# A change to a kernel

A Trainium2 kernel in raw Bass. Each change is traced through the code before it is run; then its result is given, and at the end why.

## The inputs

From the reference program:

~~~python
kernel_name = 'mk_prb_d1_jaxref_r4_eef77a'
_drawn_inputs = setup_inputs
def setup_inputs(seed: int=0):
    np.random.seed(seed)
    _w = jnp.asarray
    def _L0_attn_setup():
        import jax, jax.numpy as jnp
        import numpy as np
        B, T, D, H = (2, 512, 256, 16)
        DH = D // H
        ROPE_BASE = 10000.0
        def _rope(Xh, cos, sin):
            x0 = Xh[..., 0::2]
            x1 = Xh[..., 1::2]
            r0 = cos * x0 - sin * x1
            r1 = sin * x0 + cos * x1
            return jnp.stack((r0, r1), axis=-1).reshape(Xh.shape)
        key = jax.random.key(seed)
        ks = jax.random.split(key, 5)
        s = 1.0 / np.sqrt(D)
        return {'X': jax.random.normal(ks[0], (B, T, D), dtype=jnp.float32), 'W_q': jax.random.normal(ks[1], (D, D), dtype=jnp.float32) * s, 'W_k': jax.random.normal(ks[2], (D, D), dtype=jnp.float32) * s, 'W_v': jax.random.normal(ks[3], (D, D), dtype=jnp.float32) * s, 'W_o': jax.random.normal(ks[4], (D, D), dtype=jnp.float32) * s}
    _L0_attn_in = _L0_attn_setup()
    def _L0_ffn_setup():
        import jax, jax.numpy as jnp
        import numpy as np
        FP8_E4M3_MAX = 448.0
        def fake_quant_fp8(t):
            amax = jnp.max(jnp.abs(t))
            scale = FP8_E4M3_MAX / jnp.maximum(amax, 1e-12)
            q = (t * scale).astype(jnp.float8_e4m3fn).astype(jnp.float32)
            return q / scale
        key = jax.random.key(seed)
        k1, k2, k3 = jax.random.split(key, 3)
        d_in, d_out = (256, 256)
        x = jax.random.normal(k1, (4, 2048, d_in), dtype=jnp.float32)
        weight = jax.random.normal(k2, (d_out, d_in), dtype=jnp.float32) * (1.0 / np.sqrt(d_in))
        bias = jax.random.normal(k3, (d_out,), dtype=jnp.float32) * 0.01
        return {'x': x, 'weight': weight, 'bias': bias}
    _L0_ffn_in = _L0_ffn_setup()
    _d = {'L0_attn_X': _L0_attn_in['X'], 'L0_attn_W_q': _L0_attn_in['W_q'], 'L0_attn_W_k': _L0_attn_in['W_k'], 'L0_attn_W_v': _L0_attn_in['W_v'], 'L0_attn_W_o': _L0_attn_in['W_o'], 'L0_ffn_weight': _L0_ffn_in['weight'], 'L0_ffn_bias': _L0_ffn_in['bias']}
    _x0 = _d['L0_attn_X']
    _d['L0_attn_X'] = jax.random.normal(jax.random.fold_in(jax.random.key(seed), 1), (8, 512, 256), dtype=_x0.dtype)
    del _x0
    return _d
def setup_inputs(seed=0):
    import zlib
    import numpy as np
    out = dict(_drawn_inputs(seed))
    spreads = {}
    factors = {'L0_ffn_bias': 8.0}
    for name, (base, spread) in spreads.items():
        noise = np.random.default_rng([zlib.crc32(name.encode()), seed]).standard_normal(out[name].shape)
        drawn = base * np.exp(spread * noise) if base else spread * noise
        out[name] = jnp.asarray(drawn.astype(out[name].dtype))
    for name, factor in factors.items():
        out[name] = (out[name] * factor).astype(out[name].dtype)
    return out
~~~

## The kernel

This version passes the check below. Parts that the changes do not touch are left out, as marked.

~~~python
from contextlib import ExitStack
import numpy as np
import concourse.bass as bass
from concourse import mybir
F32 = mybir.dt.float32
BF16 = mybir.dt.bfloat16
U32 = mybir.dt.uint32
ALU = mybir.AluOpType
ACT = mybir.ActivationFunctionType
AX = mybir.AxisListType
P = 128
NB, T, D = 8, 512, 256
H, DH = 16, 16
J = DH // 2
NQ = T // P
NC = D // P
HG = 4
NG = H // HG
SLOTS = 5 * NG
PAIR = 2 * T
SCALE = float(DH) ** -0.5
EPS = 1e-5
# ... lines 23 to 26 left out
ROWS = 6 * DH
SHIFT = 2
# ... lines 29 to 33 left out
MISC = [(0, "mt", 1), (0, "qk", 0), (1, "v", 0), (2, "qk", 1), (4, "v", 1), (4, "o", 0),
        (5, "qk", 2), (6, "o", 1), (7, "qk", 3), (8, "o", 2), (8, "o", 3), (10, "at", 0), (11, "mt", 0),
        (12, "fin", 0), (13, "at", 1), (14, "fin", 1), (15, "at", 2), (16, "fin", 2), (17, "at", 3),
        (19, "fin", 3)]
SHARED_BANK = {(kind, k): i % 2 for i, (_, kind, k) in enumerate(MISC)}
HALVES = 2 * SLOTS
ST_BANK = [i % 3 for i in range(HALVES - 1)] + [1]
ST_BEFORE = [max(j for j in range(-HALVES, i) if ST_BANK[j % HALVES] == ST_BANK[i]) for i in range(HALVES)]
# ... lines 42 to 51 stand in the diff
    if u < 4:
        return [(2 * (u - 2) + half, 3, 0), (2 * (u - 2) + half, 1, P)]
    return [(2 * half + i, 2, 2 * P * i) for i in range(2)]
def attention_ffn_block(nc, x, wq, wk, wv, wo, wf, bias, cos, sin, out):
    with ExitStack() as ctx:
        def sb(name, shape, dt=F32):
            return ctx.enter_context(nc.sbuf_tensor(name, shape, dt))
        def pb(name, shape):
            return ctx.enter_context(nc.psum_tensor(name, shape, F32))
        def sem(name):
            return ctx.enter_context(nc.semaphore(name))
        wq_sb = sb("wq_sb", [P, NC, 2, P])
        wk_sb = sb("wk_sb", [P, NC, 2, P])
        wv_sb = sb("wv_sb", [P, NC, D])
        wo_sb = sb("wo_sb", [P, NC, D])
        wf_sb = sb("wf_sb", [P, NC, D])
        wf_q = sb("wf_q", [P, NC, D], BF16)
        bias_sb = sb("bias_sb", [P, D])
        cos_sb = sb("cos_sb", [P, T])
        sin_sb = sb("sin_sb", [P, T])
        ident = sb("ident", [P, P])
        ones2 = sb("ones2", [2, P])
        causal = sb("causal", [P, T])
        xnT = sb("xnT", [P, NC, NB * T])
        xn_v = sb("xn_v", [P, NC, T])
        q_st = sb("q_st", [P, 2, H, T], BF16)
        k_st = sb("k_st", [P, 2, H, T], BF16)
        v_sb = sb("v_sb", [P, NQ, H, 2 * DH])
        prob = [sb(f"prob{u}", [P, PAIR]) for u in range(5)]
        heads = sb("heads", [P, NG, T])
        prod = sb("prod", [P, 4, T])
        rot = sb("rot", [P, 2, T])
        rem = sb("rem", [P, 2, T])
        parts = sb("parts", [P, 2, 3, 2, T], BF16)
        scratch = sb("scratch", [P, 2, T], BF16)
        rowmax = sb("rowmax", [P, H * NQ])
        shift = sb("shift", [H * NQ // 2, SHIFT, P], BF16)
        rden = sb("rden", [P, H])
        attn = sb("attn", [P, NQ, D])
        attnT = sb("attnT", [P, 2, NC, P])
        x_res = sb("x_res", [P, NQ, D])
# ... lines 93 to 102 stand in the diff
        amax_d = sb("amax_d", [2, 2])
        amax_b = sb("amax_b", [P, 2])
        inv = sb("inv", [P, 2])
        scale = sb("scale", [P, 2])
        unscale = sb("unscale", [P, 2])
        both = sb("both", [P, 1])
        x_all = q_st[:, :, :, :].rearrange("p a h t -> p (a h t)").bitcast(F32).rearrange(
            "p (b n d) -> p b n d", b=NB, n=NQ)
        xn = [prob[i][:, :].rearrange("p (n d) -> p n d", n=NQ) for i in range(2)]
        qv = sb("qv", [P, NC * T])
        qe = sb("qe", [P, NC * T])
        st_ps = [pb(f"st_ps{i}", [P, T]) for i in range(3)]
        s_ps = [pb(f"s_ps{i}", [P, T]) for i in range(2)]
        o_ps = pb("o_ps", [P, T])
        m_ps = [pb(f"m_ps{i}", [P, T]) for i in range(2)]
        shared = {(kind, k): m_ps[bank] for (kind, k), bank in SHARED_BANK.items()}
# ... lines 119 to 124 stand in the diff
        res_in = sem("res_in")
        parts_out = sem("parts_out")
        stack_in = [sem(f"stack_in{g}") for g in range(NG)]
        shift_out = [sem(f"shift_out{i}") for i in range(2)]
        shift_in = [sem(f"shift_in{i}") for i in range(2)]
        y_out = sem("y_out")
# ... lines 131 to 137 stand in the diff
        xn_turned = sem("xn_turned")
        xnT_copied = sem("xnT_copied")
# ... lines 140 to 145 stand in the diff
        pv_done = sem("pv_done")
        exp_done = sem("exp_done")
        max_done = sem("max_done")
        roped = sem("roped")
# ... lines 150 to 160 left out
        agg_begun = sem("agg_begun")
        rotated = sem("rotated")
        hi_done = sem("hi_done")
        rem_done = sem("rem_done")
        mid_done = sem("mid_done")
        low_done = sem("low_done")
# ... lines 167 to 172 left out
        reader = {"qk": (roped, 4), "v": (v_copied, 2), "o": (normed, 4), "at": (at_copied, 4),
                  "fin": (fin_done, 4), "mt": (shift_done, 2)}
        ahead = {"qk": (2,) * 4, "v": (0,) * 2, "o": (-1,) * 4, "at": (-1,) * 4, "fin": (-1,) * 4, "mt": (1, 0)}
        def work(stages):
            stage_of = {2: 1, 1: 2, 0: 3, -1: 4}
            return [(s, kind, k) for s, kind, k in MISC if stage_of[ahead[kind][k]] in stages]
        block = ctx.enter_context(nc.Block())
# ... lines 180 to 186 stand in the diff
            with eng.Fori(0, (LOOP[1] - LOOP[0]) // 2) as i:
                iteration(2 * i + LOOP[0], 0, every, every)
                iteration(2 * i + LOOP[0] + 1, 1, every, every)
            iteration(6, 0, {2, 3, 4}, every)
            iteration(7, 1, {3, 4}, {2, 3, 4})
# ... lines 192 to 213 stand in the diff
                if 4 in stages:
                    wait_past(eng, y_out, 16 * (b - 1))
                    eng.dma_start(x_res[:, :, :], x[bass.ds(b - 1, 1)].rearrange("a (n p) d -> p (a n) d", p=P))\
                       .then_inc(res_in, 16)
                if 3 in stages and 2 in stages:
# ... lines 219 to 251 stand in the diff
                row = 0
                for run_ in runs:
                    rows = DH * len(run_)
                    eng.dma_start(dst[row:row + rows, par, h0:h0 + HG, :],
                                  src[DH * run_[0]:DH * run_[0] + rows, h0:h0 + HG, :]).then_inc(stack_in[g], 16)
                    row += rows
            def shift_rows(n, par, half_):
                eng.wait_ge(shift_done, 2 * n + half_ + 1)
                eng.dma_start(shift_dram[half_].rearrange("t a n -> a t n"), shift[:, :, :])\
                   .then_inc(shift_out[half_], 16)
                eng.wait_ge(shift_out[half_], 16 * (n + 1))
                h0 = half_ * (H // 2)
# ... lines 264 to 288 stand in the diff
                    u = s % 5
                    if u < 2:
                        ap, pat = prob[u].rearrange("p (h q) -> p h q", h=2)[:, :, 0:P], [[0, 2], [1, P]]
                    elif u < 4:
# ... lines 293 to 295 left out
                        ap, pat = prob[u].rearrange("p (h q) -> p h q", h=4)[:, :, 0:P], [[0, 4], [1, P]]
                    eng.wait_ge(exp_done, HALVES * b + 2 * (s + 1))
# ... lines 298 to 326 stand in the diff
                            eng.tensor_tensor(x_res[:, :, :], x_res[:, :, :],
                                              bias_sb[:, None, :].to_broadcast([P, NQ, D]), ALU.add)\
                               .then_inc(res_done, 1)
                        if s == 4:
                            eng.wait_ge(qc_done, b)
                            eng.tensor_tensor(qv[:, :], qv[:, :], qe[:, :], ALU.add).then_inc(qw_done, 1)
                        if s == 5:
                            eng.wait_ge(qw_done, b)
# ... lines 335 to 389 stand in the diff
            eng.wait_ge(wquant, 5)
            eng.tensor_scalar(scale[:, :], inv[:, :], FP8_MAX, None, ALU.mult).then_inc(wquant, 1)
# ... lines 392 to 413 stand in the diff
                    eng.wait_ge(s_full, BANKS * (b + 1) + f + 1)
                    if f == 0:
                        wait_past(eng, full["mt"], 2 * b + 1)
                    if f == BANKS // 2:
                        wait_past(eng, full["mt"], 2 * b + 2)
                    eng.sem_inc(max_begun)
                    for h, qb, col in MAX_BANKS[m]:
                        e = (2 * pair + h) * NQ + qb
                        w = P * (qb + 1)
# ... lines 423 to 438 stand in the diff
                    eng.wait_ge(full["o"], 4 * (b - 1) + qb + 1)
                    wait_past(eng, normed, 4 * (b - 1) + qb)
                    eng.reciprocal(rden[:, :, None], o[:, :, DH:DH + 1]).then_inc(recip_done, 1)
                    eng.wait_ge(recip_done, 4 * (b - 1) + qb + 1)
                    if qb == 0:
                        wait_past(eng, full["at"], 4 * (b - 1))
                    eng.tensor_tensor(attn[:, qb, :].rearrange("p (h w) -> p h w", h=H), o[:, :, 0:DH],
                                      rden[:, :, None].to_broadcast([P, H, DH]), ALU.mult).then_inc(normed, 1)
                def finish(qb):
                    bank = shared["fin", qb]
                    eng.wait_ge(full["fin"], 4 * (b - 1) + qb + 1)
# ... lines 450 to 454 left out
                def split_max(i):
                    bank = shared["mt", i]
# ... lines 457 to 459 left out
                    eng.wait_ge(full["mt"], c + 1)
                    wait_past(eng, shift_out[1 - i], 16 * (n + i))
                    eng.tensor_scalar(shift[:, 0, :], bank[0:rows, 0:P], -1.0, None, ALU.mult).then_inc(shift_hi, 1)
                    eng.wait_ge(shift_hi, c + 1)
                    eng.scalar_tensor_tensor(out=shift[:, 1, :], in0=bank[0:rows, 0:P], scalar=-1.0,
                                             in1=shift[:, 0, :], op0=ALU.mult, op1=ALU.subtract)\
                       .then_inc(shift_done, 1)
                for s in range(SLOTS):
                    if 2 in stages:
# ... lines 469 to 475 stand in the diff
                        eng.wait_ge(qv_done, b)
                        eng.tensor_scalar(qe[:, :].bitcast(U32), qv[:, :].bitcast(U32), 0x7F800000, None,
                                          ALU.bitwise_and).then_inc(qe_done, 1)
                    if s == 3 and 4 in stages:
                        eng.wait_ge(qe_done, b)
                        eng.tensor_scalar(qe[:, :], qe[:, :], 2.0 ** -6, 1.5 * 2.0 ** 20, ALU.max, ALU.mult)\
                           .then_inc(qc_done, 1)
# ... lines 483 to 505 stand in the diff
                        eng.wait_ge(pv_done, 12 * b + 3 * (g - 1) + (1, 1, 2, 2, 3)[u])
                    for half in range(2):
                        eng.wait_ge(st_full, 2 * (SLOTS * b + s) + half + 1)
                        eng.activation(prob[u][:, half * T:(half + 1) * T], st_ps[ST_BANK[2 * s + half]][:, :],
                                       ACT.Exp, scale=SCALE).then_inc(exp_done, 1)
                def copy_v(i):
                    bank = shared["v", i]
                    eng.wait_ge(full["v"], 2 * b + i + 1)
                    if i == 0:
                        wait_past(eng, pv_done, 12 * b)
                    eng.copy(v_sb[:, 2 * i:2 * i + 2, :, 0:DH],
                             bank[:, :].rearrange("p (k h w) -> p k h w", k=2, h=H)).then_inc(v_copied, 1)
                def copy_heads(bb, g):
                    eng.wait_ge(pv_done, 12 * bb + 3 * (g + 1))
                    if g == 0:
                        wait_past(eng, full["o"], 4 * bb)
                    eng.copy(heads[:, g, :], o_ps[:, :]).then_inc(heads_copied, 1)
                def copy_at(qb):
                    bank = shared["at", qb]
                    eng.wait_ge(full["at"], 4 * (b - 1) + qb + 1)
                    wait_past(eng, full["fin"], 4 * (b - 1) + max(qb - 1, 0))
                    eng.copy(attnT[:, qb % 2, :, :], bank[:, 0:D].rearrange("p (c n) -> p c n", c=NC))\
                       .then_inc(at_copied, 1)
                for s in range(SLOTS):
                    if 3 in stages:
                        exp(s)
                    if 4 in stages and s == 0:
                        wait_past(eng, xq_done, b - 1)
                        eng.mul(qv[:, :].rearrange("p (c t) -> p c t", c=NC),
                                xnT[:, :, bass.ds((b - 1) * T, T)], scale[:, 0:1]).then_inc(qv_done, 1)
                    if 4 in stages and s == 2:
                        copy_heads(b - 1, NG - 1)
                    for slot, kind, k in work(stages):
                        if slot == s and kind in ("v", "at"):
                            {"v": copy_v, "at": copy_at}[kind](k)
                    if 3 in stages and s in (7, 12, 17):
# ... lines 542 to 570 stand in the diff
                def scores(s):
                    g, u = divmod(s, 5)
                    if u == 0 and g % 2 == 0:
                        eng.wait_ge(shift_in[g // 2], 16 * (b + 1))
                    for half in range(2):
                        i = 2 * s + half
                        wait_past(eng, exp_done, HALVES * b + ST_BEFORE[i] + 1)
                        for j, kb, col in unit_parts(u, half):
                            h = g * HG + j
                            mm = eng.matmul(st_ps[ST_BANK[i]][:, col:col + T - kb * P],
                                            k_st[0:ROWS + SHIFT, par, h, kb * P:(kb + 1) * P],
                                            q_st[0:ROWS + SHIFT, par, h, kb * P:T], start=True, stop=True)
                        mm.then_inc(st_full, 1)
                        if half == 0 and 2 in stages:
                            scores_for_max(2 * s)
                def scores_for_max(f):
                    pair, m = divmod(f, len(MAX_BANKS))
                    if f % (BANKS // NG) == 0:
                        g = f // (BANKS // NG)
                        eng.wait_ge(stack_in[g], 16 * 6 * (n + 1))
                    wait_past(eng, max_done, ITEMS * n + (ITEMS_UP_TO[f - 2] if f >= 2 else ITEMS_UP_TO[f - 2] - ITEMS))
                    for i, qb, col in MAX_BANKS[m]:
                        h = 2 * pair + i
                        mm = eng.matmul(s_ps[f % 2][:, col:col + (qb + 1) * P],
# ... lines 595 to 607 stand in the diff
                        eng.wait_ge(xnv_in, 16 * (b + 1))
                    for t in range(2):
                        for c in range(NC):
                            mm = eng.matmul(bank[:, t * D:(t + 1) * D],
                                            xn_v[:, c, (2 * i + t) * P:(2 * i + t + 1) * P],
                                            wv_sb[:, c, :], start=(c == 0), stop=(c == NC - 1))
                    return mm
                def turn_heads(qb):
                    bank = shared["o", qb]
                    eng.wait_ge(heads_copied, 4 * b)
                    for g in range(NG):
                        mm = eng.transpose(bank[:, g * P:(g + 1) * P], heads[:, g, qb * P:(qb + 1) * P],
                                           ident[:, :])
                    return mm
                def turn_attn(qb):
                    bank = shared["at", qb]
                    eng.wait_ge(normed, 4 * (b - 1) + qb + 1)
                    for c in range(NC):
                        mm = eng.transpose(bank[:, c * P:(c + 1) * P], attn[:, qb, c * P:(c + 1) * P],
                                           ident[:, :])
                    return mm
                def outputs(qb):
                    bank = shared["fin", qb]
# ... lines 631 to 640 left out
                def turn_max(i):
                    bank = shared["mt", i]
                    eng.wait_ge(max_done, ITEMS * (b + ahead["mt"][i]) + ITEMS // 2 * (i + 1))
                    return eng.transpose(bank[0:H * NQ // 2, 0:P],
                                         rowmax[:, H * NQ // 2 * i:H * NQ // 2 * (i + 1)], ident[:, :])
                def pv(bb, g, step):
                    for kb in ((0,), (1, 3), (2,))[step]:
# ... lines 648 to 651 left out
                        eng.wait_ge(masked, SLOTS * bb + 5 * g + (2, 4, 5)[step])
                        for u in ((0, 1), (2, 3), (4,))[step]:
                            for i, k, col in [(i, k, T * half + col) for half in range(2)
                                              for i, k, col in unit_parts(u, half)]:
                                if k == kb:
                                    mm = eng.matmul(o_ps[32 * i:32 * i + 2 * DH, kb * P:T],
# ... lines 658 to 661 left out
                    mm.then_inc(pv_done, 1)
                todo = work(stages)
                done_before = work(before)
                def bank_free(at):
                    bank = SHARED_BANK[todo[at][1:]]
                    past = [(b, m) for m in todo[:at] if SHARED_BANK[m[1:]] == bank] or \
                           [(b - 1, m) for m in done_before if SHARED_BANK[m[1:]] == bank]
                    if past:
# ... lines 670 to 676 stand in the diff
                        scores(s)
                    elif 2 in stages:
                        scores_for_max(2 * s)
                    for at, item in enumerate(todo):
# ... lines 681 to 683 left out
                        do[item[1]](item[2]).then_inc(full[item[1]], 1)
# ... lines 685 to 693 left out
def kernel(L0_attn_X, L0_attn_W_q, L0_attn_W_k, L0_attn_W_v, L0_attn_W_o, L0_ffn_weight, L0_ffn_bias):
# ... lines 695 to 702 left out
    cos = np.ascontiguousarray(np.repeat(np.cos(angles), H, axis=0).astype(np.float32))
    sin = np.ascontiguousarray(np.repeat(np.sin(angles), H, axis=0).astype(np.float32))
# ... lines 705 to 713 left out
~~~

## The check

Each version is built for the chip and then run in the instruction-level simulator with its race detector on. The run must end, and the outputs must be finite and agree with the reference within bounds. A version can fail by a data race, a semaphore race, a deadlock, NaN or inf, wrong values, a read of memory that it has not written, or a refusal by the build. The simulator fills memory that was never written with NaN and refuses most reads of bytes that still belong to an earlier tile. The race detector takes semaphore waits and drains, with what follows from them, as order. Queue order serves between TensorE's matmuls and transposes, except in the row-tile case below; on another engine it does not order a compute instruction's write after an earlier compute instruction's read, whatever the distance. It also counts as data races, when nothing orders them, two engines on one PSUM bank and 32-partition quadrant, reads included; two matmuls from different row tiles of one tiling mode into one bank and quadrant; and two Pool instructions in which different Q7 cores both read or both write the same 16 partitions, the cores being counted from each operand's start partition. A wait on an engine's compute instruction covers its earlier compute instructions. Most reads of SBUF or PSUM bytes last written under another tensor's name are refused, padding included.

## Change 1, to the kernel above

~~~diff
--- before.py
+++ after.py
@@ -42,10 +42,13 @@
 def wait_past(eng, sem, count):
     if not (isinstance(count, int) and count <= 0):
         eng.wait_ge(sem, count)
-def over_pairs(eng, body):
-    body(0)
-    with eng.Fori(1, NB // 2) as i:
-        body(i)
+def each_batch(eng, step, between):
+    for n in range(4):
+        step(n, n % 2)
+        between(n)
+    with eng.Fori(2, NB // 2) as i:
+        for p in range(2):
+            step(2 * i + p, p)
 def unit_parts(u, half):
     if u < 2:
         return [(2 * u + half, 0, 0)]
@@ -93,10 +96,11 @@
         xq = sb("xq", [P, NC, T], BF16)
         stats = sb("stats", [P, 2, NQ, 6])
         mv_b = sb("mv_b", [P, 2, NQ, 2])
-        mv = sb("mv", [P, NB * NQ, 2])
-        ve = sb("ve", [P, NB * NQ])
-        half = sb("half", [P, NB * NQ])
-        rstd = sb("rstd", [P, NB * NQ])
+        ve = sb("ve", [P, 2, NQ])
+        nmean = sb("nmean", [P, 2, NQ])
+        half = sb("half", [P, NQ])
+        rstd = sb("rstd", [P, 2, NQ])
+        shift_x = sb("shift_x", [P, 2, NQ])
         amax = sb("amax", [P, NB + 1])
         amax2 = sb("amax2", [P, 2])
         amax_r = sb("amax_r", [2, 1])
@@ -119,6 +123,7 @@
         turn_ps = [[st_ps[0], st_ps[1]], [st_ps[2], o_ps]]
         qk_dram = nc.dram_tensor("qk_parts", [2, 2, 3, 2, J, H, T], BF16, kind="Internal").ap()
         shift_dram = nc.dram_tensor("shift_rows", [2, SHIFT, H * NQ // 2, P], BF16, kind="Internal").ap()
+        w_qk_in = sem("w_qk_in")
         w_in = sem("w_in")
         x_in = [sem(f"x_in{i}") for i in range(2)]
         xnv_in = sem("xnv_in")
@@ -131,7 +136,6 @@
         consts = sem("consts")
         ln_stat = sem("ln_stat")
         ln_agg = sem("ln_agg")
-        ln_mv = sem("ln_mv")
         ln_ve = sem("ln_ve")
         ln_rstd = sem("ln_rstd")
         xn_done = sem("xn_done")
@@ -140,6 +144,9 @@
         amax_done = sem("amax_done")
         amax_turned = sem("amax_turned")
         wquant = sem("wquant")
+        wf_scaled = sem("wf_scaled")
+        qw_exp = sem("qw_exp")
+        wo_scaled = sem("wo_scaled")
         st_full = sem("st_full")
         s_full = sem("s_full")
         full = {k: sem(f"{k}_full") for k in ("qk", "v", "o", "at", "fin", "mt")}
@@ -180,7 +187,6 @@
         LOOP = (2, 6)
         def run(eng, iteration):
             every = {1, 2, 3, 4}
-            iteration(-2, 0, {1}, set())
             iteration(-1, 1, {1, 2}, {1})
             iteration(0, 0, {1, 2, 3}, {1, 2})
             iteration(1, 1, every, {1, 2, 3})
@@ -192,22 +198,22 @@
             iteration(8, 0, {4}, {3, 4})
         @block.sync
         def _(eng):
-            for dst, src in ((wq_sb, wq), (wk_sb, wk)):
-                eng.dma_start(dst[:, :, :, :], src.rearrange("(c p) r m -> p c r m", p=P)).then_inc(w_in, 16)
-            for dst, src in ((wv_sb, wv), (wo_sb, wo), (wf_sb, wf)):
-                eng.dma_start(dst[:, :, :], src.rearrange("(c p) n -> p c n", p=P)).then_inc(w_in, 16)
-            eng.dma_start(cos_sb[:, :], cos).then_inc(w_in, 16)
-            eng.dma_start(sin_sb[:, :], sin).then_inc(w_in, 16)
-            eng.dma_start(bias_sb[:, :], bias.partition_broadcast(P)).then_inc(w_in, 16)
-            def load_x(i):
-                for p in range(2):
-                    wait_past(eng, x_in[p], 16 * i)
-                    eng.dma_start(x_all[:, bass.ds(2 * i + p, 1)].rearrange("p a n d -> p (a n) d"),
-                                  x[bass.ds(2 * i + p, 1)].rearrange("a (n p) d -> p (a n) d", p=P))\
-                       .then_inc(x_in[p], 16)
-            over_pairs(eng, load_x)
-            eng.wait_ge(xnT_copied, 2 * NB)
-            eng.dma_start(xn_v[:, :, :], xnT[:, :, 0:T]).then_inc(xnv_in, 16)
+            def load_x(n, p):
+                wait_past(eng, x_in[p], 8 * (n - p))
+                eng.dma_start(x_all[:, bass.ds(n, 1)].rearrange("p a n d -> p (a n) d"),
+                              x[bass.ds(n, 1)].rearrange("a (n p) d -> p (a n) d", p=P)).then_inc(x_in[p], 16)
+            def load_weights(n):
+                if n == 0:
+                    for dst, src in ((wq_sb, wq), (wk_sb, wk)):
+                        eng.dma_start(dst[:, :, :, :], src.rearrange("(c p) r m -> p c r m", p=P))\
+                           .then_inc(w_qk_in, 16)
+                    eng.dma_start(cos_sb[:, :], cos).then_inc(w_qk_in, 16)
+                    eng.dma_start(sin_sb[:, :], sin).then_inc(w_qk_in, 16)
+                elif n == 3:
+                    for dst, src in ((wf_sb, wf), (wv_sb, wv), (wo_sb, wo)):
+                        eng.dma_start(dst[:, :, :], src.rearrange("(c p) n -> p c n", p=P)).then_inc(w_in, 16)
+                    eng.dma_start(bias_sb[:, :], bias.partition_broadcast(P)).then_inc(w_in, 16)
+            each_batch(eng, load_x, load_weights)
             def iteration(b, par, stages, before):
                 if 3 in stages:
                     shift_rows(b, par, 1)
@@ -219,33 +225,38 @@
                     eng.wait_ge(full["v"], 2 * (b + 1))
                     eng.dma_start(xn_v[:, :, :], xnT[:, :, bass.ds((b + 1) * T, T)]).then_inc(xnv_in, 16)
                 if 1 in stages:
-                    n = b + 2
-                    eng.wait_ge(low_done, 2 * n + 1)
-                    eng.dma_start(qk_view(par, 0),
-                                  parts[:, 0].rearrange("p t r n -> p (t r) n")).then_inc(parts_out, 16)
-                    eng.wait_ge(parts_out, 32 * n + 16)
-                    for g in range(2):
-                        read_stack(b, par, g, "q", 3 in stages)
+                    query_stacks(b + 2, par, 3 in stages)
                 if 2 in stages:
                     shift_rows(b + 1, 1 - par, 0)
                 if 1 in stages:
-                    eng.wait_ge(low_done, 2 * n + 2)
-                    eng.dma_start(qk_view(par, 1),
-                                  parts[:, 1].rearrange("p t r n -> p (t r) n")).then_inc(parts_out, 16)
-                    eng.wait_ge(parts_out, 32 * n + 32)
-                    for g in range(NG):
-                        read_stack(b, par, g, "k", 3 in stages)
-                        if g >= 2:
-                            read_stack(b, par, g, "q", False)
+                    key_stacks(b + 2, par, 3 in stages)
                 if 4 in stages:
                     eng.wait_ge(fin_done, 4 * b)
                     eng.dma_start(out[bass.ds(b - 1, 1)].rearrange("a (n p) d -> p (a n) d", p=P),
                                   x_res[:, :, :]).then_inc(y_out, 16)
             def qk_view(par, which):
                 return qk_dram[par, which].rearrange("t r j h n -> (j h) (t r) n")
-            def read_stack(b, par, g, which, busy):
+            def query_stacks(n, par, busy):
+                eng.wait_ge(low_done, 2 * n + 1)
+                eng.dma_start(qk_view(par, 0),
+                              parts[:, 0].rearrange("p t r n -> p (t r) n")).then_inc(parts_out, 16)
+                eng.wait_ge(parts_out, 32 * n + 16)
+                if isinstance(n, int) and n < 2:
+                    eng.wait_ge(xn_done, NB // 2 * NQ * (n + 1))
+                for g in range(2):
+                    read_stack(n, par, g, "q", busy)
+            def key_stacks(n, par, busy):
+                eng.wait_ge(low_done, 2 * n + 2)
+                eng.dma_start(qk_view(par, 1),
+                              parts[:, 1].rearrange("p t r n -> p (t r) n")).then_inc(parts_out, 16)
+                eng.wait_ge(parts_out, 32 * n + 32)
+                for g in range(NG):
+                    read_stack(n, par, g, "k", busy)
+                    if g >= 2:
+                        read_stack(n, par, g, "q", False)
+            def read_stack(n, par, g, which, busy):
                 if busy:
-                    eng.wait_ge(st_full, HALVES * b + 10 * (g + 1))
+                    eng.wait_ge(st_full, HALVES * (n - 2) + 10 * (g + 1))
                 h0 = g * HG
                 dst, runs, w = (q_st, Q_PARTS, 0) if which == "q" else (k_st, K_PARTS, 1)
                 src = qk_dram[par, w].rearrange("t r j h n -> (t r j) h n")
@@ -264,25 +275,52 @@
                 eng.dma_start(q_st[ROWS:ROWS + SHIFT, par, h0:h0 + H // 2, :],
                               shift_dram[half_].rearrange("t a n -> t (a n)").rearrange(
                                   "t (h n) -> t h n", h=H // 2)).then_inc(shift_in[half_], 16)
+            query_stacks(0, 0, False)
+            key_stacks(0, 0, False)
+            eng.wait_ge(xnT_copied, 2 * NB)
+            eng.dma_start(xn_v[:, :, :], xnT[:, :, 0:T]).then_inc(xnv_in, 16)
             run(eng, iteration)
             eng.wait_ge(y_out, 16 * NB)
         @block.gpsimd
         def _(eng):
             eng.memset(ident[:, :], 0.0).then_inc(consts, 1)
+            eng.memset(half[:, :], -0.5).then_inc(consts, 1)
             eng.memset(causal[:, :], 0.0).then_inc(consts, 1)
             eng.memset(ones2[:, :], 1.0).then_inc(consts, 1)
-            eng.memset(half[:, :], -0.5).then_inc(consts, 1)
-            eng.memset(v_sb[:, :, :, :], 1.0).then_inc(consts, 1)
-            eng.wait_ge(consts, 5)
-            eng.memset(k_st[ROWS:ROWS + SHIFT, :, :, :].rearrange("p a h t -> p (a h t)").bitcast(F32),
-                       float(np.array([0x3F803F80], np.uint32).view(np.float32)[0])).then_inc(consts, 1)
-            eng.wait_ge(consts, 6)
+            eng.wait_ge(consts, 4)
             eng.affine_select(out=ident[:, :], in_=ident[:, :], compare_op=ALU.not_equal, fill=1.0,
                               base=0, pattern=[[-1, P]], channel_multiplier=1).then_inc(consts, 1)
             eng.affine_select(out=causal[:, T - P:T], in_=causal[:, T - P:T], compare_op=ALU.is_ge, fill=NEG,
                               base=0, pattern=[[-1, P]], channel_multiplier=1).then_inc(consts, 1)
-            eng.wait_ge(ln_ve, 1)
-            eng.tensor_tensor(rstd[:, :], ve[:, :], half[:, :], ALU.pow).then_inc(ln_rstd, 1)
+            def invert(n, p):
+                eng.wait_ge(ln_ve, 2 * n + 2)
+                wait_past(eng, xn_done, NQ * (n - 1))
+                eng.tensor_tensor(rstd[:, p, :], ve[:, p, :], half[:, :], ALU.pow).then_inc(ln_rstd, 1)
+                eng.wait_ge(ln_rstd, 2 * n + 1)
+                eng.tensor_tensor(shift_x[:, p, :], nmean[:, p, :], rstd[:, p, :], ALU.mult).then_inc(ln_rstd, 1)
+            def rotate(n, w):
+                eng.wait_ge(roped, 4 * n + 2 * w + 2)
+                wait_past(eng, rem_done, 2 * n + w)
+                eng.tensor_tensor(rot[:, 0, :], prod[:, 0, :], prod[:, 2, :], ALU.subtract).then_inc(rotated, 1)
+                eng.tensor_tensor(rot[:, 1, :], prod[:, 1, :], prod[:, 3, :], ALU.add).then_inc(rotated, 1)
+            def remainder(n, w):
+                eng.wait_ge(rotated, 4 * n + 2 * w + 2)
+                eng.wait_ge(hi_done, 2 * n + w + 1)
+                wait_past(eng, low_done, 2 * n + w)
+                eng.tensor_tensor(rem[:, :, :], rot[:, :, :], parts[:, w, 0], ALU.subtract).then_inc(rem_done, 1)
+            def low(n, w):
+                eng.wait_ge(mid_done, 2 * n + w + 1)
+                eng.tensor_tensor(parts[:, w, 2], rem[:, :, :], parts[:, w, 1], ALU.subtract).then_inc(low_done, 1)
+            def parts_of_first(n):
+                if n == 2:
+                    rotate(0, 0)
+                if n == 3:
+                    remainder(0, 0)
+                    rotate(0, 1)
+                    low(0, 0)
+                    remainder(0, 1)
+                    low(0, 1)
+            each_batch(eng, invert, parts_of_first)
             def iteration(b, par, stages, before):
                 n = b + 2
                 def mask(s):
@@ -298,29 +336,16 @@
                     eng.sem_inc(mask_begun)
                     eng.affine_select(out=ap, in_=ap, compare_op=ALU.is_ge, fill=0.0, base=0,
                                       pattern=pat, channel_multiplier=-1).then_inc(masked, 1)
-                def rotate(w):
-                    eng.wait_ge(roped, 4 * n + 2 * w + 2)
-                    wait_past(eng, rem_done, 2 * n + w)
-                    eng.tensor_tensor(rot[:, 0, :], prod[:, 0, :], prod[:, 2, :], ALU.subtract).then_inc(rotated, 1)
-                    eng.tensor_tensor(rot[:, 1, :], prod[:, 1, :], prod[:, 3, :], ALU.add).then_inc(rotated, 1)
-                def remainder(w):
-                    eng.wait_ge(rotated, 4 * n + 2 * w + 2)
-                    eng.wait_ge(hi_done, 2 * n + w + 1)
-                    wait_past(eng, low_done, 2 * n + w)
-                    eng.tensor_tensor(rem[:, :, :], rot[:, :, :], parts[:, w, 0], ALU.subtract).then_inc(rem_done, 1)
-                def low(w):
-                    eng.wait_ge(mid_done, 2 * n + w + 1)
-                    eng.tensor_tensor(parts[:, w, 2], rem[:, :, :], parts[:, w, 1], ALU.subtract).then_inc(low_done, 1)
                 for s in range(SLOTS):
                     if 3 in stages:
                         mask(s)
                     if 1 in stages:
                         if s in (3, 8):
-                            rotate(s // 8)
+                            rotate(n, s // 8)
                         if s in (6, 11):
-                            remainder(s // 11)
+                            remainder(n, s // 11)
                         if s in (9, 14):
-                            low(s // 14)
+                            low(n, s // 14)
                     if 4 in stages:
                         if s == 7:
                             eng.wait_ge(res_in, 16 * b)
@@ -335,55 +360,72 @@
                             wait_past(eng, full["fin"], 4 * (b - 1))
                             eng.tensor_tensor(xq.rearrange("p c t -> p (c t)"), qv[:, :], qe[:, :],
                                               ALU.subtract).then_inc(xq_done, 1)
-            eng.wait_ge(w_in, 16 * 8)
+            nw = NC * D
+            eng.wait_ge(wquant, 8)
+            eng.tensor_tensor(qv[:, 0:nw], qv[:, 0:nw], qe[:, 0:nw], ALU.add).then_inc(wquant, 1)
+            eng.wait_ge(wquant, 9)
+            eng.tensor_tensor(wf_q[:, :, :].rearrange("p c n -> p (c n)"), qv[:, 0:nw], qe[:, 0:nw],
+                              ALU.subtract).then_inc(wquant, 1)
+            eng.memset(v_sb[:, :, :, :], 1.0).then_inc(consts, 1)
+            eng.wait_ge(consts, 7)
+            eng.memset(k_st[ROWS:ROWS + SHIFT, :, :, :].rearrange("p a h t -> p (a h t)").bitcast(F32),
+                       float(np.array([0x3F803F80], np.uint32).view(np.float32)[0])).then_inc(consts, 1)
+            eng.wait_ge(consts, 8)
+            eng.wait_ge(w_in, 16 * 4)
             run(eng, iteration)
         @block.vector
         def _(eng):
-            with eng.Fori(0, NB // 2) as i:
-                for p in range(2):
-                    eng.wait_ge(x_in[p], 16 * (i + 1))
-                    for t in range(NQ):
-                        eng.bn_stats(stats[:, p, t, :],
-                                     x_all[:, bass.ds(2 * i + p, 1), t, :].rearrange("p a d -> p (a d)"))\
-                           .then_inc(ln_stat, 1)
-                    eng.wait_ge(ln_stat, 8 * i + 4 * (p + 1))
-                    eng.sem_inc(agg_begun)
-                    for t in range(NQ):
-                        eng.bn_aggr(mv_b[:, p, t, :], stats[:, p, t, :]).then_inc(ln_agg, 1)
-                    eng.wait_ge(ln_agg, 8 * i + 4 * (p + 1))
-                    eng.tensor_copy(mv[:, bass.ds((2 * i + p) * NQ, NQ), :], mv_b[:, p, :, :]).then_inc(ln_mv, 1)
-            eng.wait_ge(ln_mv, NB)
-            eng.tensor_scalar(ve[:, :], mv[:, :, 1], EPS, None, ALU.add).then_inc(ln_ve, 1)
-            eng.wait_ge(ln_rstd, 1)
-            def normalise(i):
-                for p in range(2):
-                    if p == 0:
-                        wait_past(eng, xn_turned, 4 * i - 2)
-                    else:
-                        wait_past(eng, xn_turned, 4 * i)
-                    for t in range(NQ):
-                        row = (2 * i + p) * NQ + t
-                        eng.tensor_scalar(xn[p][:, t, :],
-                                          x_all[:, bass.ds(2 * i + p, 1), t, :].rearrange("p a d -> p (a d)"),
-                                          mv[:, bass.ds(row, 1), 0], rstd[:, bass.ds(row, 1)],
-                                          ALU.subtract, ALU.mult).then_inc(xn_done, 1)
-                    eng.wait_ge(xn_done, 8 * i + 4 * (p + 1))
-                    eng.tensor_reduce(amax[:, bass.ds(2 * i + p, 1)], xn[p], AX.XY, ALU.max,
-                                      apply_absolute_value=True).then_inc(amax_done, 1)
-            over_pairs(eng, normalise)
-            eng.wait_ge(w_in, 16 * 8)
+            def statistics(n, p):
+                eng.wait_ge(x_in[p], 8 * (n - p) + 16)
+                for t in range(NQ):
+                    eng.bn_stats(stats[:, p, t, :], x_all[:, bass.ds(n, 1), t, :].rearrange("p a d -> p (a d)"))\
+                       .then_inc(ln_stat, 1)
+                eng.wait_ge(ln_stat, NQ * (n + 1))
+                eng.sem_inc(agg_begun)
+                for t in range(NQ):
+                    eng.bn_aggr(mv_b[:, p, t, :], stats[:, p, t, :]).then_inc(ln_agg, 1)
+                eng.wait_ge(ln_agg, NQ * (n + 1))
+                wait_past(eng, ln_rstd, 2 * (n - 1))
+                eng.tensor_scalar(ve[:, p, :], mv_b[:, p, :, 1], EPS, None, ALU.add).then_inc(ln_ve, 1)
+                eng.tensor_scalar(nmean[:, p, :], mv_b[:, p, :, 0], -1.0, None, ALU.mult).then_inc(ln_ve, 1)
+                if not (isinstance(n, int) and n == 0):
+                    largest(n - 1, 1 - p)
+            def largest(n, p):
+                eng.wait_ge(xn_done, NQ * (n + 1))
+                eng.tensor_reduce(amax[:, bass.ds(n, 1)], xn[p], AX.XY, ALU.max,
+                                  apply_absolute_value=True).then_inc(amax_done, 1)
+            def rope(n, k):
+                bank = shared["qk", k]
+                r = k % 2
+                eng.wait_ge(full["qk"], 4 * n + k + 1)
+                if r == 0:
+                    wait_past(eng, rotated, 4 * n + k)
+                a, c = (prod[:, 0, :], prod[:, 1, :]) if r == 0 else (prod[:, 3, :], prod[:, 2, :])
+                eng.tensor_tensor(a, bank[:, :], cos_sb[:, :], ALU.mult)
+                eng.tensor_tensor(c, bank[:, :], sin_sb[:, :], ALU.mult).then_inc(roped, 1)
+            def rope_first(n):
+                if n == 2:
+                    eng.wait_ge(w_qk_in, 16 * 4)
+                    rope(0, 0)
+                    rope(0, 1)
+                if n == 3:
+                    rope(0, 2)
+                    rope(0, 3)
+            each_batch(eng, statistics, rope_first)
+            largest(NB - 1, 1)
+            eng.wait_ge(w_in, 16 * 4)
             eng.tensor_reduce(amax[:, NB:NB + 1], wf_sb[:, :, :], AX.XY, ALU.max,
                               apply_absolute_value=True).then_inc(amax_done, 1)
             eng.wait_ge(amax_done, NB + 1)
             eng.tensor_reduce(amax2[:, 0:1], amax[:, 0:NB], AX.X, ALU.max).then_inc(amax_done, 1)
             eng.tensor_copy(amax2[:, 1:2], amax[:, NB:NB + 1]).then_inc(amax_done, 1)
             eng.wait_ge(amax_turned, 1)
-            eng.tensor_reduce(amax_r[:, :], m_ps[0][0:2, 0:P], AX.X, ALU.max).then_inc(wquant, 1)
-            eng.wait_ge(consts, 8)
+            eng.tensor_reduce(amax_r[:, :], s_ps[0][0:2, 0:P], AX.X, ALU.max).then_inc(wquant, 1)
+            eng.wait_ge(consts, 6)
             eng.wait_ge(wquant, 1)
             eng.tensor_scalar(amax_d[:, :], ident[0:2, 0:2], amax_r[:, 0:1], None, ALU.mult).then_inc(wquant, 1)
             eng.wait_ge(amax_turned, 2)
-            eng.tensor_scalar(amax_b[:, :], m_ps[0][:, 0:2], 1e-12, None, ALU.max).then_inc(wquant, 1)
+            eng.tensor_scalar(amax_b[:, :], s_ps[0][:, 0:2], 1e-12, None, ALU.max).then_inc(wquant, 1)
             eng.wait_ge(wquant, 3)
             eng.reciprocal(inv[:, :], amax_b[:, :]).then_inc(wquant, 1)
             eng.tensor_scalar(unscale[:, :], amax_b[:, :], 1.0 / FP8_MAX, None, ALU.mult).then_inc(wquant, 1)
@@ -392,22 +434,12 @@
             eng.tensor_tensor(both[:, :], unscale[:, 0:1], unscale[:, 1:2], ALU.mult).then_inc(wquant, 1)
             eng.wait_ge(wquant, 7)
             nw = NC * D
-            wf_f = wf_sb[:, :, :].rearrange("p c n -> p (c n)")
-            eng.tensor_scalar(qv[:, 0:nw], wf_f, scale[:, 1:2], None, ALU.mult).then_inc(wquant, 1)
-            eng.wait_ge(wquant, 8)
+            eng.wait_ge(wf_scaled, 1)
             eng.tensor_scalar(qe[:, 0:nw].bitcast(U32), qv[:, 0:nw].bitcast(U32), 0x7F800000, None,
-                              ALU.bitwise_and).then_inc(wquant, 1)
-            eng.wait_ge(wquant, 9)
+                              ALU.bitwise_and).then_inc(qw_exp, 1)
+            eng.wait_ge(qw_exp, 1)
             eng.tensor_scalar(qe[:, 0:nw], qe[:, 0:nw], 2.0 ** -6, 1.5 * 2.0 ** 20, ALU.max, ALU.mult)\
                .then_inc(wquant, 1)
-            eng.wait_ge(wquant, 10)
-            eng.tensor_tensor(qv[:, 0:nw], qv[:, 0:nw], qe[:, 0:nw], ALU.add).then_inc(wquant, 1)
-            eng.wait_ge(wquant, 11)
-            eng.tensor_tensor(wf_q[:, :, :].rearrange("p c n -> p (c n)"), qv[:, 0:nw], qe[:, 0:nw],
-                              ALU.subtract).then_inc(wquant, 1)
-            eng.tensor_scalar(wo_sb[:, :, :], wo_sb[:, :, :], scale[:, 0:1], scale[:, 1:2], ALU.mult, ALU.mult)\
-               .then_inc(wquant, 1)
-            eng.wait_ge(wquant, 13)
             def iteration(b, par, stages, before):
                 def row_max(f):
                     pair, m = divmod(f, len(MAX_BANKS))
@@ -423,16 +455,6 @@
                         eng.tensor_tensor_reduce(scratch[:, f % 2, col:col + w], s_ps[f % 2][:, col:col + w],
                                                  causal[:, T - w:T], 1.0, NEG, ALU.add, ALU.max,
                                                  rowmax[:, e:e + 1]).then_inc(max_done, 1)
-                def rope(k):
-                    bank = shared["qk", k]
-                    n = b + 2
-                    r = k % 2
-                    eng.wait_ge(full["qk"], 4 * n + k + 1)
-                    if r == 0:
-                        wait_past(eng, rotated, 4 * n + k)
-                    a, c = (prod[:, 0, :], prod[:, 1, :]) if r == 0 else (prod[:, 3, :], prod[:, 2, :])
-                    eng.tensor_tensor(a, bank[:, :], cos_sb[:, :], ALU.mult)
-                    eng.tensor_tensor(c, bank[:, :], sin_sb[:, :], ALU.mult).then_inc(roped, 1)
                 def norm(qb):
                     bank = shared["o", qb]
                     o = bank[:, :].rearrange("p (h w) -> p h w", h=H)
@@ -469,7 +491,7 @@
                         row_max(2 * s)
                     for slot, kind, k in work(stages):
                         if slot == s and kind in ("qk", "o", "fin", "mt"):
-                            {"qk": rope, "o": norm, "fin": finish, "mt": split_max}[kind](k)
+                            {"qk": lambda i: rope(b + 2, i), "o": norm, "fin": finish, "mt": split_max}[kind](k)
                     if 2 in stages:
                         row_max(2 * s + 1)
                     if s == 1 and 4 in stages:
@@ -483,23 +505,48 @@
             run(eng, iteration)
         @block.scalar
         def _(eng):
-            with eng.Fori(0, NB // 2) as i:
-                for p in range(2):
-                    for c in range(NC):
-                        eng.wait_ge(xn_turned, 4 * i + 2 * p + c + 1)
-                        eng.copy(xnT[:, c, bass.ds((2 * i + p) * T, T)], turn_ps[p][c][:, :])\
-                           .then_inc(xnT_copied, 1)
-            eng.wait_ge(consts, 8)
-            eng.wait_ge(wquant, 13)
+            def normalise(n, p):
+                eng.wait_ge(ln_rstd, 2 * n + 2)
+                wait_past(eng, amax_done, n - 1)
+                wait_past(eng, xn_turned, 2 * n - 2)
+                for t in range(NQ):
+                    eng.activation(xn[p][:, t, :], x_all[:, bass.ds(n, 1), t, :].rearrange("p a d -> p (a d)"),
+                                   ACT.Identity, bias=shift_x[:, p, t:t + 1], scale=rstd[:, p, t:t + 1])\
+                       .then_inc(xn_done, 1)
+                if not (isinstance(n, int) and n == 0):
+                    copy_turned(n - 1, 1 - p)
+            def copy_turned(n, p):
+                for c in range(NC):
+                    eng.wait_ge(xn_turned, 2 * n + c + 1)
+                    eng.copy(xnT[:, c, bass.ds(n * T, T)], turn_ps[p][c][:, :]).then_inc(xnT_copied, 1)
+            def high(n, w):
+                eng.wait_ge(rotated, 4 * n + 2 * w + 2)
+                wait_past(eng, parts_out, 32 * n)
+                eng.copy(parts[:, w, 0], rot[:, :, :]).then_inc(hi_done, 1)
+            def middle(n, w):
+                eng.wait_ge(rem_done, 2 * n + w + 1)
+                eng.copy(parts[:, w, 1], rem[:, :, :]).then_inc(mid_done, 1)
+            def parts_of_first(n):
+                if n == 3:
+                    for w in range(2):
+                        high(0, w)
+                        middle(0, w)
+            each_batch(eng, normalise, parts_of_first)
+            copy_turned(NB - 1, 1)
+            nw = NC * D
+            eng.wait_ge(wquant, 7)
+            eng.mul(qv[:, 0:nw], wf_sb[:, :, :].rearrange("p c n -> p (c n)"), scale[:, 1:2]).then_inc(wf_scaled, 1)
+            eng.wait_ge(w_in, 16 * 4)
+            eng.mul(wo_sb[:, :, :], wo_sb[:, :, :], scale[:, 0:1]).then_inc(wo_scaled, 1)
+            eng.wait_ge(wo_scaled, 1)
+            eng.mul(wo_sb[:, :, :], wo_sb[:, :, :], scale[:, 1:2]).then_inc(wo_scaled, 1)
             def iteration(b, par, stages, before):
                 n = b + 2
-                def high(w):
-                    eng.wait_ge(rotated, 4 * n + 2 * w + 2)
-                    wait_past(eng, parts_out, 32 * n)
-                    eng.copy(parts[:, w, 0], rot[:, :, :]).then_inc(hi_done, 1)
-                def middle(w):
-                    eng.wait_ge(rem_done, 2 * n + w + 1)
-                    eng.copy(parts[:, w, 1], rem[:, :, :]).then_inc(mid_done, 1)
+                if 3 in stages and 3 not in before:
+                    eng.wait_ge(consts, 7)
+                    eng.wait_ge(amax_done, NB)
+                if 4 in stages and 4 not in before:
+                    eng.wait_ge(wquant, 10)
                 def exp(s):
                     g, u = divmod(s, 5)
                     if g > 0 or not isinstance(b, int) or b > 0:
@@ -542,29 +589,44 @@
                         copy_heads(b, s // 5 - 1)
                     if 1 in stages:
                         if s in (5, 10):
-                            high(s // 10)
+                            high(n, s // 10)
                         if s in (8, 13):
-                            middle(s // 13)
+                            middle(n, s // 13)
             run(eng, iteration)
         @block.tensor
         def _(eng):
-            eng.wait_ge(consts, 8)
-            def turn_rows(i):
-                for p in range(2):
-                    eng.wait_ge(xn_done, 8 * i + 4 * (p + 1))
-                    wait_past(eng, xnT_copied, 4 * i)
-                    for c in range(NC):
-                        for t in range(NQ):
-                            mm = eng.transpose(turn_ps[p][c][:, t * P:(t + 1) * P],
-                                               xn[p][:, t, c * P:(c + 1) * P], ident[:, :])
-                        mm.then_inc(xn_turned, 1)
-            over_pairs(eng, turn_rows)
+            eng.wait_ge(consts, 6)
+            def turn_rows(n, p):
+                eng.wait_ge(xn_done, NQ * (n + 1))
+                wait_past(eng, xnT_copied, 2 * (n - 1))
+                for c in range(NC):
+                    for t in range(NQ):
+                        mm = eng.transpose(turn_ps[p][c][:, t * P:(t + 1) * P],
+                                           xn[p][:, t, c * P:(c + 1) * P], ident[:, :])
+                    mm.then_inc(xn_turned, 1)
+            def project(n, k):
+                w = (wq_sb, wk_sb)[k // 2]
+                for c in range(NC):
+                    mm = eng.matmul(shared["qk", k][:, :], w[:, c, k % 2, :], xnT[:, c, bass.ds(n * T, T)],
+                                    start=(c == 0), stop=(c == NC - 1))
+                return mm
+            def project_first(n):
+                if n in (1, 2):
+                    for k in (2 * n - 2, 2 * n - 1):
+                        if k == 0:
+                            eng.wait_ge(w_qk_in, 16 * 4)
+                            eng.wait_ge(xnT_copied, 2)
+                        else:
+                            earlier = [j for j in range(k) if SHARED_BANK["qk", j] == SHARED_BANK["qk", k]]
+                            if earlier:
+                                eng.wait_ge(roped, earlier[-1] + 1)
+                        project(0, k).then_inc(full["qk"], 1)
+            each_batch(eng, turn_rows, project_first)
             eng.wait_ge(amax_done, NB + 3)
-            eng.transpose(m_ps[0][0:2, 0:P], amax2[:, :], ident[:, :]).then_inc(amax_turned, 1)
+            eng.transpose(s_ps[0][0:2, 0:P], amax2[:, :], ident[:, :]).then_inc(amax_turned, 1)
             eng.wait_ge(wquant, 2)
-            eng.matmul(m_ps[0][:, 0:2], ones2[:, :], amax_d[:, :], start=True, stop=True).then_inc(amax_turned, 1)
-            eng.wait_ge(w_in, 16 * 8)
-            eng.wait_ge(wquant, 13)
+            eng.matmul(s_ps[0][:, 0:2], ones2[:, :], amax_d[:, :], start=True, stop=True).then_inc(amax_turned, 1)
+            eng.wait_ge(wquant, 3)
             eng.wait_ge(xnT_copied, 2 * NB)
             def iteration(b, par, stages, before):
                 n = b + 1
@@ -595,13 +657,6 @@
                                         q_st[0:ROWS, 1 - par, h, qb * P:(qb + 1) * P],
                                         k_st[0:ROWS, 1 - par, h, 0:(qb + 1) * P], start=True, stop=True)
                     mm.then_inc(s_full, 1)
-                def project(k):
-                    bank = shared["qk", k]
-                    w = (wq_sb, wk_sb)[k // 2]
-                    for c in range(NC):
-                        mm = eng.matmul(bank[:, :], w[:, c, k % 2, :], xnT[:, c, bass.ds((b + 2) * T, T)],
-                                        start=(c == 0), stop=(c == NC - 1))
-                    return mm
                 def project_v(i):
                     bank = shared["v", i]
                     if i == 0:
@@ -670,7 +725,13 @@
                         b_, (_, kind, k) = past[-1]
                         done, per = reader[kind]
                         eng.wait_ge(done, per * (b_ + ahead[kind][k]) + k + 1)
-                do = {"qk": project, "v": project_v, "o": turn_heads, "at": turn_attn, "fin": outputs,
+                if 3 in stages and 3 not in before:
+                    eng.wait_ge(consts, 8)
+                    eng.wait_ge(w_in, 16 * 4)
+                if 4 in stages and 4 not in before:
+                    eng.wait_ge(wquant, 10)
+                    eng.wait_ge(wo_scaled, 2)
+                do = {"qk": lambda k: project(b + 2, k), "v": project_v, "o": turn_heads, "at": turn_attn, "fin": outputs,
                       "mt": turn_max}
                 for s in range(SLOTS):
                     if 3 in stages:
~~~

### Trace

1. Hunks in order.
- `over_pairs` becomes `each_batch`: n = 0..3 unrolled, each followed by `between(n)`, then a loop over n = 4..7.
- `mv` is removed; `ve`, `rstd` are reshaped per parity and `half` to `[P, NQ]`; `nmean`, `shift_x` are new.
- Semaphores `w_qk_in`, `wf_scaled`, `qw_exp`, `wo_scaled` added, `ln_mv` removed.
- `iteration(-2, ...)` removed; stage 1 of batch 0 moves into the prologue.
- Sync: x loads interleaved with weights; `query_stacks`, `key_stacks`; `read_stack` takes n; both called for n = 0 before `run`.
- Pool: constants reordered, `invert`, `rotate`, `remainder`, `low`, weight rounding, late memsets of `v_sb` and `k_st`.
- Vector: `statistics`, `largest`, `rope`; the amax turn moves from `m_ps[0]` to `s_ps[0]`.
- Scalar: `normalise`, `copy_turned`, `high`, `middle`, scaling of `qv` and `wo_sb`.
- Tensor: `turn_rows`, `project_first`, new waits before stages 3 and 4.

2. `x_in`. `load_x` waits `8 * (n - p)`: 0, 0, 16, 16, ..., 48 for n = 7. `statistics` waits 16 more: n = 7 needs 64, four loads of that parity. One DMA is in flight per semaphore. `w_qk_in` gets four DMAs, waited at 64; `w_in` four, waited at 64. Counts agree.

3. The alias `x_all` over `q_st`. `q_st` holds 2·16·512·2 = 32768 bytes per partition; a batch of x is 4·256·4 = 4096 bytes, so parity 0 covers batches 0..3 and parity 1 batches 4..7. `query_stacks(0, 0)` writes parity 0 after `xn_done >= 16`: the activations on batches 0..3 are finished, and these follow the `bn_stats` through `ln_ve` and `ln_rstd`. n = 1 waits for 32. The q reads in `key_stacks` are issued later by the same sequencer, past that wait. The x loads all precede on Sync, so nothing blocks them. Closed by `eng.wait_ge(xn_done, NB // 2 * NQ * (n + 1))`.

4. Statistics buffers. `ve[:, p]` and `nmean[:, p]` for n are rewritten after `ln_rstd >= 2(n-1)`, both Pool reads of batch n-2. `stats` for n: the `bn_aggr` reads of n-2 were waited through `ln_agg`. `mv_b[:, p]` for n: its readers are the two `tensor_scalar` of n-2; `ln_stat >= 4(n+1)` is a wait on later Vector instructions and covers them. `rstd`, `shift_x` for n wait `xn_done >= 4(n-1)`, the readers of n-2. `half` is covered by Pool's `consts >= 4`. `xn[p]` waits `amax_done >= n-1` and `xn_turned >= 2n-2`, both readers of n-2. The values x·rstd − mean·rstd are the same normalisation.

5. Turn banks. `turn_rows(n)` waits `xnT_copied >= 2(n-1)`: copies of n-2, same parity. Scalar issues `copy_turned(n-1)` inside `normalise(n)`, so for its banks `turn_rows(n)` needs only `normalise(n-1)`'s tail. No cycle there.

6. Prologue progress. MISC indices of qk 0..3 are 1, 3, 6, 8: banks 1, 1, 0, 0.
- Tensor after n = 1: k = 0 needs `xnT_copied >= 2`, given in `normalise(1)`. k = 1 needs `roped >= 1`, given by Vector after `statistics(2)`.
- `statistics(2)` needs `ln_rstd >= 2` and `xn_done >= 8`; `normalise(1)` waits `xn_turned >= 0`. Met; `rope(0,0)`, `project(0,1)`, `rope(0,1)` run.
- `invert(2)` needs `ln_ve >= 6`; `rotate(0,0)` needs `roped >= 2`. `normalise(2)` needs `amax_done >= 1`, `xn_turned >= 2`. Then `turn_rows(2)`, `project(0,2)` on fresh `m_ps[0]`, `project(0,3)` needing `roped >= 3`.
- `statistics(3)` needs `xn_done >= 12`, met; `rope(0,2)` needs `full["qk"] >= 3`, `rotated >= 2`, met; `rope(0,3)` follows.
- `invert(3)`, then `normalise(3)` (`amax_done >= 2`, `xn_turned >= 4`, then copy with `xn_turned >= 6`), met.
- Pool and Scalar alternate: `high(0,0)`, `remainder(0,0)`, `rotate(0,1)` with `roped >= 4`, `rem_done >= 1`; `middle(0,0)`, `low(0,0)`; `high(0,1)` with `rotated >= 4`; `remainder(0,1)`, `middle(0,1)`, `low(0,1)`. All met.
- n = 4..7 continue: `normalise(7)` needs `amax_done >= 6`, from `statistics(6)`. The prologue ends.

7. Does `rotate(0,1)` overwrite `rot` too early? `rem_done >= 1` follows `hi_done >= 1`, so both readers are done. `rem` waits `low_done`, which follows `mid_done`. Closed.

8. `wquant` counts. Vector gives 1..7, then 8 from the `qe` scaling; Pool gives 9 and 10 after waiting for 8. Each Vector pair (4,5 and 6,7) is waited only at its end. Scalar's `qv` write waits 7, which follows the `w_in` wait on Vector. Stage 4 on Scalar rewrites `qv` after `wquant >= 10`; Vector's `qe` write follows via `qv_done`. Tensor waits 10 and `wo_scaled >= 2`. Consistent.

9. `s_ps[0]`. The transpose, Vector's reduce, the matmul and Vector's read are chained by `amax_turned` 1, `wquant` 2, `amax_turned` 2, `wquant` 3. Tensor's first `scores_for_max` follows `wquant >= 3`. Closed.

10. First iteration, b = -1, `before = {1}`. `bank_free` for the first qk item on bank 1 falls back to (b-1, qk 1): `roped >= 4·0+1+1 = 2`; bank 0 to qk 3: `roped >= 4`. These match the prologue's last users. `("mt", 0)` finds its predecessor in `todo`.

11. The memset of `k_st[96:98]`. Rows 96..97 are disjoint from `read_stack` rows 0..95. Readers use `ROWS + SHIFT` only in `scores`, behind `consts >= 8`. `consts` counts: 4 memsets, 2 selects, `v_sb` 7, `k_st` 8. Scalar's `copy_v` writes `v_sb` after `consts >= 7`: the three v-free iterations aside, `ahead["v"] = 0` is stage 3, where the wait stands. The shift rows of `q_st` are written after `shift_done`, far past `xn_done >= 32`: Tensor passed `xnT_copied >= 16`.

12. Pool neighbours. The rule against different Q7 cores touching the same 16 partitions counts from each operand's start partition. `k_st[96:98]` is written by core 0; `v_sb` partitions 96.. by core 6; `consts >= 7` and `>= 8` fence it on both sides, and the wait at 7 covers the earlier `wf_q` subtract. `ones2` starts at partition 0, so core 0 matches, and the other operands start at 0 too. The Trainium skill, GPSIMD Engine Reference, states that consecutive Pool instructions are no barrier between cores; the fences supply one.

13. `prob[0]`, `prob[1]` alias `xn`. First `exp` at b = 0 waits `amax_done >= 8` for Vector's reads and `st_full` for Tensor's transposes. `st_ps` and `o_ps` are reused after `xnT_copied >= 16`. `xn_v` loads after the same count; its first reader waits `xnv_in >= 16`. Removed waits: `w_in` on Tensor returns at stage 3; `scale` is read on Scalar after `wquant >= 7`; `both` is covered by Vector's own wait at 7. `finish` and `outputs` bodies are left out.

14. Operands. `activation` with pointer scale and bias on fp32, and Scalar `mul` with a pointer, are legal forms; Pool's bf16 subtract touches SBUF only. The pointer offsets are static; only the input carries a register offset. SBUF shrinks slightly. Register use inside the loops cannot be counted from the printed lines.

15. Weighing. No wait is left unmet and every moved access has an ordering line. The riskiest new access is the stack DMA into `q_st` while x batches still live there, closed by the `xn_done` wait in `query_stacks`. The forecast is a pass.

Verdict before the run: it passes the check (chance of passing: 66 in 100).

### Result

The version passed the check.

## Why change 1 passed

A near version failed with a data race:

~~~text
RaceCondition: Serialization hazard (Pool instruction with Q7 core 0 writing SBUF partitions 96-111 then Pool instruction with Q7 core 6 writing SBUF partitions 96-111): the earlier instruction is Pool instruction #39 and engine Pool is only synchronized with Pool instructions through #38 when the current instruction issues; two Q7 cores both reading, or both writing, the same 16 SBUF partitions at the same time can corrupt data and hang the Pool engine (seen on trn2 hardware). Make the Pool engine wait for the earlier instruction's completion before it issues the current one.
Earlier instruction:
[cut]
~~~

From that version to this one:

~~~diff
--- before.py
+++ after.py
@@ -371,4 +371,5 @@
             eng.memset(k_st[ROWS:ROWS + SHIFT, :, :, :].rearrange("p a h t -> p (a h t)").bitcast(F32),
                        float(np.array([0x3F803F80], np.uint32).view(np.float32)[0])).then_inc(consts, 1)
+            eng.wait_ge(consts, 8)
             eng.wait_ge(w_in, 16 * 4)
             run(eng, iteration)
~~~

The place most open to failure is the end of the Pool prologue, where the change moved `eng.memset(k_st[ROWS:ROWS + SHIFT, ...])` directly in front of `run(eng, iteration)`. `ROWS = 6 * DH = 96`, so this operand starts at partition 96, and the check counts cores from the operand's start: core 0 writes partitions 96-111. The next Pool instruction is likely the first subtract of `rotate(1, 0)` in iteration b = -1, which writes `rot[:, 0, :]` over 128 partitions; there core 6 writes partitions 96-111. That matches the message. Its printed part names no tensors, but the one added line waits for this memset, so the earlier instruction is settled; the later one is likely.

The rule comes from the check and the message: two Pool instructions in which different cores write the same 16 partitions need a completion wait, even on different tensors. The waits in between, on `w_in`, `roped` and `rem_done`, do not follow from the memset. `eng.wait_ge(consts, 8)` does: four memsets, two selects and `v_sb` make 7, this memset 8. The old kernel fenced the same memset with `consts >= 5` and `consts >= 6`.

The Trainium skill, GPSIMD Engine Reference, says consecutive Pool instructions are no barrier between cores, but describes a stale read; the message covers write against write. The chip: not run.

The trace in hindsight. Step 12 decided it: it counted cores from the start partition, found core 0 against core 6 on partitions 96-111, and named `consts >= 7` and `consts >= 8` as the two fences; the near version fails without the second. Step 11 miscounts: with `iteration(-2, ...)` removed, two iterations lack stage 3 and so `copy_v` (b = -1 and b = 8), not three; its conclusion stands. Step 15 ranked the `q_st` alias above this fence; no run tests that alias separately. Step 13 left the bodies of `finish` and `outputs` unseen, and step 14 left register use open; the pass settles these for the build and the simulator only.

To carry over. When a Pool instruction whose operand starts at a non-zero partition is moved, check it against the Pool instructions before and after its new place, not only its direct neighbours: where different Q7 cores both read or both write the same 16 partitions and nothing orders the two, that side needs a wait that covers the earlier instruction's completion, or an explicit drain, even where the tensors differ.
